# A change to a kernel

A Trainium2 kernel in raw Bass. Each change is traced through the code before it is run; then its result is given, and at the end why.

## The kernel

This version passes the check below. Parts that the changes do not touch are left out, as marked.

~~~python
import concourse.bass as bass
from concourse import mybir
from contextlib import ExitStack
P = 128
BATCH, SEQ = 4, 256
TOK = BATCH * SEQ
NT = TOK // P
TPB = SEQ // P
HALF = TOK // 2
TPH = NT // 2
E, HID = 8, 256
HB = HID // P
HALVES = ((0, TPH), (TPH, NT))
CHUNKS = ((0, TPH), (TPH, NT - TPB), (NT - TPB, NT))
ORDER = (0, 2, 1)
# ... lines 16 to 18 left out
G = HEADS // HPG
GROUPS = G * BATCH
QUAD = 32
COPIES = 4
SHIFT_ROW = COPIES - 1
ROTATION = 3
TURNED_AT = (2 * G - 1, 3 * G - 1, 4 * G - 1)
WARM_UP = 4
EPS = 1e-5
ATT_SCALE = HD ** -0.5
# ... lines 29 to 35 stand in the diff
    bf16, fp16 = mybir.dt.bfloat16, mybir.dt.float16
    i32, u32 = mybir.dt.int32, mybir.dt.uint32
    ALU = mybir.AluOpType
    ACT = mybir.ActivationFunctionType
    AX = mybir.AxisListType
    stack = ExitStack()
    with stack:
# ... lines 43 to 46 left out
        def plain(ap):
            return ap.bitcast(fp32)
        const = sb("const", [P, N_CONST])
        small = sb("small", [P, N_SMALL])
        ident = const[:, C_ID:C_ID + P]
        ident16 = sb("ident16", [P, P], bf16)
        expo = sb("expo", [P, NT])
        wl = sb("wl", [P, 4, P])
        bl = sb("bl", [P, P])
        wg = sb("wg", [P, E])
        wgs = sb("wgs", [P, 2, E], r32)
# ... lines 58 to 61 left out
        wq = sb("wq", [P, P])
        wk = sb("wk", [P, P])
        wv = sb("wv", [P, P])
        wo = sb("wo", [P, P])
        bo = sb("bo", [P, P])
        fk = sb("fk", [P, P], bf16)
        fb = sb("fb", [P, P], bf16)
        xs = sb("xs", [P, NT, P])
        xn = sb("xn", [P, NT, P])
        xT = sb("xT", [P, 2, TOK], r32)
        ctx = sb("ctx", [P, NT, P])
        ctxT = sb("ctxT", [P, TOK])
# ... lines 74 to 77 left out
        cT = sb("cT", [P, TOK])
        cpT = sb("cpT", [P, TOK])
        att = sb("att", [P, NT, SEQ])
# ... lines 81 to 83 left out
        nmax = sb("nmax", [P, NT])
        rsum = sb("rsum", [P, NT])
        rinv = sb("rinv", [P, NT])
        bsum = sb("bsum", [P, 2])
        cv = sb("cv", [P, NT])
        cw = sb("cw", [P, NT])
        bnmax = sb("bnmax", [BATCH, 1])
        bden = sb("bden", [BATCH, 2])
        bcol = sb("bcol", [P, TPB, BATCH])
        q2c = sb("q2c", [P, BATCH])
        w14 = sb("w14", [P, BATCH, P])
# ... lines 95 to 99 left out
        spare = sb("spare", [P, 1])
# ... lines 101 to 103 left out
        brow, bnorm = rwb[0:BATCH, 1, 0:SEQ], rwb[0:BATCH, 1, SEQ:2 * SEQ]
# ... lines 105 to 129 left out
        rs = sb("rs", [P, 3])
# ... lines 131 to 137 left out
        kq = sb("kq", [P, P], bf16)
        kovf = sb("kovf", [P, P], fp16)
        kv, kr = bl[:, :], rwb[:, 0, P:2 * P]
        res = cT[:, :].rearrange("p (t d) -> p t d", t=NT)
        lone = {i: stack.enter_context(nc.psum_tensor(f"bank{i}", [P, 512], fp32)) for i in (0, 1, 2, 7)}
# ... lines 143 to 148 stand in the diff
        def turning(m):
            return (2 - m) % ROTATION
        def score_bank(m, r):
            if m == 0 and r < HPG - 1:
                return 6
            return (turning(m) - (0, 1, 0, 2)[r]) % ROTATION
        def turn_bank(b, t):
            return 2 * t if b == BATCH - 1 else 7
        def output_bank(m):
            return m - (GROUPS - 2) if m >= GROUPS - 2 else 7
        def y_bank(n):
# ... lines 160 to 168 stand in the diff
           y_ps y_w y_out y_scaled y_added x3T_ps x3T_s q_ps q_hi q_lo bo_added
          s1_ps s1_max mT_ps qa_s s2_ps p_s v_s pv_ps o_ev oT_ps den_s ao_s aoT_ps aoT_ev wo_ps x3_s
          rs_s kv_s kovf_s fv_s q_s ovf_s f_s r_s r_pool nmr_s xq_s fT_ps fT_ev f_ps y_s
          yz_s out_s""".split()
        S = {n: sem(n) for n in names}
        block = stack.enter_context(nc.Block())
        @block.sync
        def _(sp):
# ... lines 177 to 189 stand in the diff
                    sp.dma_start(out[c:P:COPIES, g, :], plain(x[g * QUAD:(g + 1) * QUAD, n, cols]))\
                        .then_inc(S[f"staged{g}"], 16)
            sp.wait_ge(S["w12_hi"], E)
            sp.wait_ge(S["w12_lo"], E)
            sp.dma_start(kstage[SHIFT_ROW:P:COPIES, :, :], fixed_d).then_inc(S["fixed"], 16)
            sp.wait_ge(S["k_hi"], 1)
            sp.wait_ge(S["k_lo"], 1)
            for g in range(G):
                copied(kstage, kx, g, (0, 0, 1), slice(0, TOK))
            sp.wait_ge(S["q_hi"], 1)
            sp.wait_ge(S["q_lo"], 1)
            sp.wait_ge(S["kst_s"], G)
            for g in range(G):
                copied(qstage[0], qx, g, (0, 1, 0), slice(0, HALF))
            sp.wait_ge(S["y_ps"], UNITS)
            sp.dma_start(qstage[1][SHIFT_ROW:P:COPIES, :, :], fixed_d[:, :, 0:HALF]).then_inc(S["fixed"], 16)
            sp.wait_ge(S["q_hi"], 2)
            sp.wait_ge(S["q_lo"], 2)
            sp.wait_ge(S["qst_s"], G)
# ... lines 209 to 215 left out
        def _(pool):
            pool.memset(expo[:, :], -0.5)
            pool.memset(negm[:, :, :, :], 0.0)
            pool.memset(vones[:, :, :, :], 0.0).then_inc(S["v_zero"], 1)
            pool.wait_ge(S["v_zero"], 1)
            pool.memset(vones[:, :, :, HD:HD + 1], 1.0).then_inc(S["setup"], 1)
            def inverse_deviation(n, part, span):
                tiles = slice(*span)
                pool.wait_ge(S["var_s"], 2 * (n - 1) + part + 1)
                pool.tensor_tensor(rstd[:, tiles], vpe[:, tiles], expo[:, tiles], ALU.pow).then_inc(S["rstd_s"], 1)
                pool.wait_ge(S["rstd_s"], 2 * (n - 1) + part + 1)
            pool.wait_ge(S["setup"], 1)
            for h in range(2):
                inverse_deviation(1, h, HALVES[h])
            pool.wait_ge(S["ld_bl"], 16)
            for h in range(2):
                tiles = slice(*HALVES[h])
                pool.wait_ge(S["ln1"], HALVES[h][1])
# ... lines 234 to 254 stand in the diff
                pool.tensor_scalar(nmr[:, tiles], mv[:, tiles, 0], -1.0, None, ALU.mult).then_inc(S["nm3"], 1)
                pool.wait_ge(S["nm3"], part + 1)
                pool.tensor_tensor(nmr[:, tiles], nmr[:, tiles], rstd[:, tiles], ALU.mult).then_inc(S["mr3"], 1)
                pool.wait_ge(S["mr3"], part + 1)
            pool.wait_ge(S["k_hi"], 1)
            pool.tensor_tensor(kx[:, 1, :], kraw[:, :], plain(kx[:, 0, :]), ALU.subtract).then_inc(S["k_lo"], 1)
            deviation_and_shift(0)
            def stacked(g, to, stage, count, done):
                pool.wait_ge(S[f"staged{g}"], 16 * (COPIES - 1) * count)
                pool.tensor_copy(to, stage[:, g, :]).then_inc(S[done], 1)
            pool.wait_ge(S["fixed"], 16)
            for g in range(G):
                stacked(g, kst[:, g, :], kstage, 1, "kst_s")
            pool.wait_ge(S["uv_ps"], HB * (E + G))
            for g in range(G):
                stacked(g, qst[:, g, 0:HALF], qstage[0], 2, "qst_s")
            def values(b, first):
                if not first:
                    pool.wait_ge(S["pv_ps"], G * b)
                pool.wait_ge(S["v_ev"], 2)
                src = vall[:, TPB * b:TPB * (b + 1), :]
                pool.tensor_copy(vones[:, :, :, 0:HD], src.rearrange("p t (h d) -> p t h d", h=HEADS))\
                    .then_inc(S["v_s"], 1)
                pool.wait_ge(S["v_s"], b + 1)
            def add_bias(h):
                tiles = slice(*HALVES[h])
# ... lines 281 to 285 left out
            def weigh_copied(n):
                e, k = n % E, (n - LAST) % 2
                tiles = slice(*HALVES[n // E])
# ... lines 289 to 304 left out
            pool.wait_ge(S["fixed"], 2 * 16)
# ... lines 306 to 313 left out
            pool.tensor_tensor(fq[:, cols], fv[:, cols], fe[:, cols], ALU.add).then_inc(S["r_pool"], 1)
            inverse_deviation(4, 2, CHUNKS[2])
        @block.scalar
        def _(act):
            act.dma_start(const[:, :], const_d).then_inc(S["ld_const"], 16)
            act.dma_start(small[:, :], small_d).then_inc(S["ld_small"], 16)
            act.dma_start(wc, wc_d).then_inc(S["ld_wc"], 16)
            act.dma_start(bl[:, :], bl_d).then_inc(S["ld_bl"], 16)
            act.dma_start(wg[:, :], wg_d).then_inc(S["ld_wg"], 16)
# ... lines 323 to 339 stand in the diff
                    act.copy(w12[:, e, 0, :], w12raw[:, e, :]).then_inc(S["w12_hi"], 1)
            def turned(b):
                act.wait_ge(S["aT_ps"], b + 1)
                act.copy(attT[:, b, :, :], bk[2 + b][:, :]).then_inc(S["aT_ev2"], 1)
# ... lines 344 to 384 stand in the diff
            def normed_hi(h):
                act.wait_ge(S["xT_ps"], h + 1)
                act.copy(xT[:, 0, h * HALF:(h + 1) * HALF], bk[4 + h][:, :]).then_inc(S["xT_hi"], 1)
            def keys_out(h):
# ... lines 389 to 400 stand in the diff
                    act.activation(silus[:, k, :], bk[2 * k][:, :], ACT.Silu).then_inc(S["silu_s"], 1)
            def third_scaled(t):
                act.wait_ge(S["mr3"], t // TPH + 1)
                act.activation(xn[:, t, :], xs[:, t, :], ACT.Identity, scale=rstd[:, t:t + 1],
                               bias=nmr[:, t:t + 1]).then_inc(S["ln3"], 1)
            def logits_out(h):
                act.wait_ge(S["logitT_ps"], h + 1)
                act.copy(logitT[:, h * HALF:(h + 1) * HALF], bk[6][0:E, :]).then_inc(S["logitT_ev"], 1)
            def gap_tanh(h):
                tiles = slice(*HALVES[h])
                act.wait_ge(S["gap_s"], h + 1)
                act.activation(gap[:, 1, tiles], gap[:, 0, tiles], ACT.Tanh, scale=0.5).then_inc(S["gap_tanh"], 1)
# ... lines 413 to 416 left out
            def queries_hi(h):
                act.wait_ge(S["q_ps"], h + 1)
                act.copy(qx[:, 0, h * HALF:(h + 1) * HALF], bk[7][:, :]).then_inc(S["q_hi"], 1)
# ... lines 420 to 441 left out
            def act_group(m):
# ... lines 443 to 456 left out
                if m == 2:
                    for t in range(*HALVES[1]):
                        third_scaled(t)
                if m >= 2:
                    o_copy(m - 1)
# ... lines 462 to 475 stand in the diff
                    for t in range(*HALVES[0]):
                        third_scaled(t)
                if n == E + 3:
                    third_turned(0, TPH, 6, 0)
            act.activation(spare[:, :], const[:, C_ZERO:C_ZERO + 1], ACT.Exp)
# ... lines 481 to 483 left out
            def chunk_norm(c):
                act.wait_ge(S["nmr_s"], 1)
                for t in range(*CHUNKS[c]):
                    act.activation(f16[:, t * P:(t + 1) * P], xs[:, t, :], ACT.Identity, scale=rstd[:, t:t + 1],
                                   bias=nmr[:, t:t + 1]).then_inc(S["ln4_act"], 1)
            def chunk_v(c):
                cols = slice(CHUNKS[c][0] * P, CHUNKS[c][1] * P)
                if c == 1:
                    act.wait_ge(S["ln4_act"], TPB)
                else:
                    act.wait_ge(S["ln4"], TPH + TPB * (c // 2))
# ... lines 495 to 504 left out
            def chunk_scaled(c):
                cols = slice(CHUNKS[c][0] * P, CHUNKS[c][1] * P)
                act.wait_ge(S["f_ps"], ORDER.index(c) + 1)
                act.activation(yb[:, cols], bk[3 + c][:, 0:(CHUNKS[c][1] - CHUNKS[c][0]) * P], ACT.Copy,
                               scale=rs[:, 2:3]).then_inc(S["y_s"], 1)
# ... lines 510 to 525 left out
        def _(dve):
            def moments(n, span, ready):
# ... lines 528 to 532 left out
                for t in range(*span):
                    dve.wait_ge(S["stats_s"], NT * (n - 1) + t + 1)
                    dve.bn_aggr(mv[:, t, :], stats[:, t, :]).then_inc(S["mean_s"], 1)
                variance(n, span)
            def variance(n, span):
                dve.wait_ge(S["mean_s"], NT * (n - 1) + span[1])
                dve.tensor_scalar(vpe[:, slice(*span)], mv[:, slice(*span), 1], EPS, None, ALU.add)\
                    .then_inc(S["var_s"], 1)
            def scaled(n, part, span, out=xn):
                dve.wait_ge(S["mean_s"], NT * (n - 1) + span[1])
                dve.wait_ge(S["rstd_s"], 2 * (n - 1) + part + 1)
                for t in range(*span):
                    dve.tensor_scalar(out[:, t, :], xs[:, t, :], mv[:, t, 0:1], rstd[:, t:t + 1],
                                      ALU.subtract, ALU.mult).then_inc(S[f"ln{n}"], 1)
            def norm(n, ready):
                for h in range(2):
                    moments(n, HALVES[h], ready)
# ... lines 550 to 558 stand in the diff
                                  AX.X, ALU.max, negate=True).then_inc(S["s_max"], 1)
            def inverse_sum(b):
# ... lines 561 to 568 stand in the diff
                for t in tiles:
                    dve.tensor_tensor_reduce(ccT[:, t * P:(t + 1) * P], xn[:, t, :], wc, 1.0, 0.0, ALU.mult, ALU.add,
                                             cw[:, t:t + 1]).then_inc(S["cw_s"], 1)
# ... lines 572 to 610 stand in the diff
                    .then_inc(S["f_s"], 1)
                dve.wait_ge(S["f_s"], base + 1)
                dve.tensor_scalar(e, e, 2.0 ** -6, 1.5 * 2.0 ** 20, ALU.max, ALU.mult).then_inc(S["f_s"], 1)
                dve.wait_ge(S["f_s"], base + 2)
            def round_to_power(v, e, q, base):
                dve.tensor_tensor(q, v, e, ALU.add).then_inc(S["r_s"], 1)
                dve.wait_ge(S["r_s"], base + 1)
                dve.tensor_tensor(q, q, e, ALU.subtract).then_inc(S["q_s"], 1)
            def overflowed(dst, q, ovf, q_s, q_count, ovf_s, count):
                dve.wait_ge(S[q_s], q_count)
                dve.wait_ge(S[ovf_s], count)
                dve.scalar_tensor_tensor(dst, ovf, 0.0, q, ALU.mult, ALU.add).then_inc(S["xq_s"], 1)
            def product(h):
# ... lines 624 to 643 stand in the diff
                                  bk[4 + h][:, :].rearrange("p (t d) -> p t d", t=TPH), ALU.add)\
                    .then_inc(S["z_add"], 1)
            def added_moments(h):
                moments(2, HALVES[h], lambda t: dve.wait_ge(S["z_add"], h + 1))
            def normed_lo(h):
                cols = slice(h * HALF, (h + 1) * HALF)
# ... lines 650 to 663 stand in the diff
                dve.tensor_copy(logit[:, tiles, :], bk[7][:, 0:TPH * E].rearrange("p (t e) -> p t e", t=TPH))\
                    .then_inc(S["logit_ev"], 1)
                dve.wait_ge(S["logit_ev"], h + 1)
                for t in range(*HALVES[h]):
                    dve.max(top[:, t, :], logit[:, t, :]).then_inc(S["top_s"], 1)
                dve.wait_ge(S["top_s"], TPH * (h + 1))
                dve.tensor_copy(leader, top[:, tiles, 0]).then_inc(S["route_s"], 1)
# ... lines 671 to 673 left out
            def routing(h):
                tiles = slice(*HALVES[h])
# ... lines 676 to 679 left out
                dve.tensor_copy(topf, topi[:, tiles, 0:2]).then_inc(S["route_s"], 1)
# ... lines 681 to 731 left out
            def maxima(m, *pieces):
                for r in pieces:
# ... lines 734 to 736 left out
                    c0 = SHIFT_ROW + QUAD * r
# ... lines 738 to 747 left out
            def normalise(b, t):
                bank = bk[turn_bank(b, t)]
# ... lines 750 to 762 left out
            def dve_group(m):
# ... lines 764 to 783 left out
                if m == GROUPS - 1:
                    moments(4, CHUNKS[0], lambda t: dve.wait_ge(S["x3_s"], t // TPB + 1))
                    add_attention(b - 1, slice(TPB * (b - 1), TPB * b))
# ... lines 787 to 796 stand in the diff
                if n == UNITS - 2:
                    dve.wait_ge(S["setup"], 1)
                if n >= UNITS - 2:
# ... lines 800 to 808 left out
            def chunk_out(c):
                cols = slice(CHUNKS[c][0] * P, CHUNKS[c][1] * P)
                tiles = slice(*CHUNKS[c])
# ... lines 812 to 819 left out
            def shift(c):
                tiles = slice(*CHUNKS[c])
# ... lines 822 to 831 left out
                    dve.tensor_tensor(fq[:, cols], fq[:, cols], fe[:, cols], ALU.subtract).then_inc(S["q_s"], 1)
                else:
                    round_to_power(fv[:, cols], fe[:, cols], fq[:, cols], ORDER.index(c))
            def chunk_overflowed(c):
                cols = slice(CHUNKS[c][0] * P, CHUNKS[c][1] * P)
                count = ORDER.index(c) + 1
# ... lines 838 to 859 left out
        def _(pe):
# ... lines 861 to 863 left out
                return pe.matmul(out, w[1], x[0], start=False, stop=stop)
            def turn(ln, out, bank, h):
                for t in range(TPH):
# ... lines 867 to 875 stand in the diff
            pe.wait_ge(S["setup"], 1)
            for _ in range(WARM_UP):
                pe.matmul(bk[7][:, 0:SEQ], negm[:, 0, 0, :], negm[:, 1, :, :].rearrange("p t c -> p (t c)"),
# ... lines 879 to 893 stand in the diff
                        ins = pe.transpose(bk[2 + b][:, q * SEQ + t * P:q * SEQ + (t + 1) * P],
# ... lines 895 to 947 stand in the diff
                    cols = slice(tile * P, (tile + 1) * P)
                    pe.matmul(out, c2qT[:, cols], wl[:, 1, :], start=t == 0, stop=False)
                    pe.matmul(out, ccT[:, cols], wl[:, 2, :], start=False, stop=False)
            def contexted(h):
                for t in range(TPH):
                    tile = h * TPH + t
                    pe.wait_ge(S["w14_s"], tile // TPB + 1)
# ... lines 955 to 981 stand in the diff
                    pe.wait_ge(S["logitT_ev"], 1)
                cols = slice(h * HALF, (h + 1) * HALF)
                ins = three(bk[6][0:E, :], (wgs[:, 0, :], wgs[:, 1, :]), (xT[:, 0, cols], xT[:, 1, cols]), True, True)
# ... lines 985 to 994 left out
            def up(n, blocks=range(HB)):
                h, e = n // E, n % E
                pe.wait_ge(S["w12_lo"], e + 1)
                cols = slice(h * HALF, (h + 1) * HALF)
                x = (xT[:, 0, cols], xT[:, 1, cols])
                for k in blocks:
                    if n == 0 and k == 1:
                        pe.wait_ge(S["k_out"], 2)
                    for w, used in enumerate(("silu_s", "hid_s")):
                        if n > 0:
                            pe.wait_ge(S[used], HB * (n - 1) + k + 1)
                        c0 = w * HID + k * P
                        ins = three(bk[2 * k + w][:, :], (w12[:, e, 0, c0:c0 + P], w12[:, e, 1, c0:c0 + P]),
                                    x, True, True)
                    ins.then_inc(S["uv_ps"], 1)
            def down(n):
# ... lines 1011 to 1019 left out
                for t in range(TPH):
                    rows = slice(t * P, (t + 1) * P)
# ... lines 1022 to 1029 left out
            def scores(m, r):
# ... lines 1031 to 1046 left out
                rows, c0 = slice(QUAD * r, QUAD * (r + 1)), b * SEQ
# ... lines 1048 to 1059 left out
            def shifted_scores(m):
# ... lines 1061 to 1064 left out
                g, c0 = m % G, m // G * SEQ
                for t in range(TPB):
                    for j in range(HPG):
                        if m > 0 and t == 0 and j % 2 == 0:
                            pe.wait_ge(S["p_s"], 2 * (m - 1) + j // 2 + 1)
                        rows = slice(QUAD * j, QUAD * (j + 1))
# ... lines 1071 to 1074 left out
            def outputs(m):
                bank = output_bank(m)
# ... lines 1077 to 1129 left out
            def pe_group(m):
# ... lines 1131 to 1153 left out
                    bank7_free(m)
                    outputs(m - 1)
                if final:
                    output_layer(BATCH - 2)
# ... lines 1158 to 1169 stand in the diff
                up(n)
                if n == 4:
                    logits_turned(1)
                if n == UNITS - 5:
                    turn("ln3", "x3T_ps", 6, 0)
# ... lines 1175 to 1204 left out
            def chunk_turn(c):
                pe.wait_ge(S["xq_s"], ORDER.index(c) + 2)
                for t in range(*CHUNKS[c]):
                    c0 = (t - CHUNKS[c][0]) * P // 2
# ... lines 1209 to 1211 left out
            def chunk_product(c):
                pe.wait_ge(S["fT_ev"], ORDER.index(c) + 1)
                for t in range(*CHUNKS[c]):
                    c0 = (t - CHUNKS[c][0]) * P
# ... lines 1216 to 1225 left out
def kernel(**inputs):
# ... lines 1227 to 1231 left out
    def rows(v):
        return np.ascontiguousarray(np.broadcast_to(v.reshape(1, -1), (P, v.size)))
    def tiles(v):
        return np.ascontiguousarray(v.reshape(NT, P, P).transpose(1, 0, 2))
    fixed = np.zeros((QUAD, G, TOK), np.float32)
    fixed[::HD] = 1.0
    const = np.zeros((P, N_CONST), np.float32)
    const[:, C_IOTA:C_IOTA + E] = np.arange(E)
    const[:, C_ID:C_ID + P] = np.eye(P)
# ... lines 1241 to 1247 stand in the diff
        "wl": np.ascontiguousarray(a["L0_xattn_W_l"].T.reshape(4, P, P).transpose(1, 0, 2)),
        "bl": rows(a["L0_xattn_b_l"]), "wg": a["L0_ffn_Wg"],
        "w12": np.ascontiguousarray(np.concatenate([a["L0_ffn_W1"], a["L0_ffn_W2"]], axis=2).transpose(1, 0, 2)),
        "w3": np.ascontiguousarray(a["L0_ffn_W3"].reshape(E, HB, P, P).transpose(2, 0, 1, 3).reshape(P, E, HB * P)),
        "wq": a["L1_xattn_W_q"], "wk": a["L1_xattn_W_k"], "wv": a["L1_xattn_W_v"], "wo": a["L1_xattn_W_o"],
        "bo": rows(a["L1_xattn_b_o"]), "fixed": fixed, "fk": a["L1_ffn_kernel"], "fb": rows(a["L1_ffn_bias"]),
# ... lines 1254 to 1261 left out
~~~

## The check

Each version is built for the chip and then run in the instruction-level simulator with its race detector on. The run must end, and the outputs must be finite and agree with the reference within bounds. A version can fail by a data race, a semaphore race, a deadlock, NaN or inf, wrong values, a read of memory that it has not written, or a refusal by the build. The simulator fills memory that was never written with NaN and refuses most reads of bytes that still belong to an earlier tile.

## Change 1, to the kernel above

~~~diff
--- before.py
+++ after.py
@@ -29,7 +29,7 @@
 C_IOTA, C_ID = 0, E
 C_ZERO = C_IOTA
 N_CONST = C_ID + P
-S_WCQ, S_WQ, S_B, S_SIN, S_SK, N_SMALL = 0, 1, 2, 5, 6, 7
+S_WCQ, S_WQ, S_B, S_SIN, S_SK, S_WC, N_SMALL = 0, 1, 2, 5, 6, 7, 8
 def build(nc, x_d, ctx_d, ctxT_d, small_d, wc_d, const_d, wl_d, bl_d, wg_d, w12_d, w3_d,
           wq_d, wk_d, wv_d, wo_d, bo_d, fixed_d, fk_d, fb_d, out_d):
     fp32, r32 = mybir.dt.float32, mybir.dt.float32r
@@ -143,6 +143,7 @@
         pair = [stack.enter_context(nc.psum_tensor(f"banks{i}{i + 1}", [P, 1024], fp32)) for i in (3, 5)]
         bk = [lone[i] if i in lone else pair[(i - 3) // 2][:, 512 * ((i - 3) % 2):512 * ((i - 3) % 2 + 1)]
               for i in range(8)]
+        dots = bk[7][:, 24:24 + TPH]
         leader = bk[7][:, 64:64 + TPH]
         topf, shares = (bk[7][:, c0:c0 + 2 * TPH].rearrange("p (t r) -> p t r", r=2) for c0 in (72, 80))
         second = bk[7][:, P:P + TPH * E].rearrange("p (t e) -> p t e", t=TPH)
@@ -160,9 +161,9 @@
             return 7 if n >= UNITS - 2 else 4 + n % 2
         LAST = UNITS - 3
         names = """
-          ld_x0 ld_x1 ld_ctx ld_const ld_small ld_wc ld_fk ld_bl ld_wl ld_wg ld_w12 ld_w3 ld_att stored setup ident16_s v_zero w12_hi w12_lo k_ps k_out k_hi k_lo fixed staged0 staged1 staged2 staged3 kst_s qst_s
+          ld_x0 ld_x1 ld_ctx ld_ctxT ld_const ld_small ld_wc ld_fk ld_bl ld_wl ld_wg ld_w12 ld_w3 ld_att stored setup ident16_s v_zero w12_hi w12_lo k_ps k_out k_hi k_lo fixed staged0 staged1 staged2 staged3 kst_s qst_s
           wg_hi wg_lo v_ps v_ev bl_added stats_s var_s mean_s rstd_s ln1     ln2
-            nm3 mr3 ln3     ln4 ln4_act cT_ps cT_ev cT_ev2 cpT_ev cw_s wl0_ps s_ps s_max s_exp s_rinv s_norm s_norm2 aT_ps
+            nm3 mr3 ln3     ln4 ln4_act cT_ps cT_ev cpT_ev cpT_ev2 cw_s wl0_ps s_ps s_max s_exp s_rinv s_norm aT_ps
           aT_ev aT_ev2 c2q_ps c2q_ev cc_ev bsum_s cv_s row_ps row_max row_exp row_inv row_norm bcol_ps bcol_ev q2c_ps q2c_ev
           w14_s z_ps z_add xT_ps xT_hi xT_lo logitT_ps logitT_ev logit_ps logit_ev top_s topi_s gap_s gap_tanh
           route_s uv_ps silu_s hid_s
@@ -177,13 +178,17 @@
             for h in range(2):
                 tiles = slice(*HALVES[h])
                 sp.dma_start(xs[:, tiles, :], x_d[:, tiles, :]).then_inc(S[f"ld_x{h}"], 16)
-            sp.dma_start(ctxT[:, :], ctxT_d).then_inc(S["ld_ctx"], 16)
+            sp.dma_start(ctxT[:, :], ctxT_d).then_inc(S["ld_ctxT"], 16)
             sp.dma_start(ctx[:, :, :], ctx_d).then_inc(S["ld_ctx"], 16)
             sp.dma_start(wl[:, :, :], wl_d).then_inc(S["ld_wl"], 16)
+            for dst, src in ((wq[:, :], wq_d), (wk[:, :], wk_d), (wv[:, :], wv_d), (wo[:, :], wo_d), (bo[:, :], bo_d),
+                             (fb[:, :], fb_d)):
+                sp.dma_start(dst, src).then_inc(S["ld_att"], 16)
             sp.wait_ge(S["ld_x1"], 16)
             sp.wait_ge(S["ld_const"], 16)
             sp.dma_start(w12raw, w12_d).then_inc(S["ld_w12"], 16)
-            sp.wait_ge(S["ld_ctx"], 32)
+            sp.wait_ge(S["ld_ctxT"], 16)
+            sp.wait_ge(S["ld_ctx"], 16)
             sp.dma_start(w3raw, w3_d).then_inc(S["ld_w3"], 16)
             def copied(out, x, g, parts, cols):
                 for c, n in enumerate(parts):
@@ -234,21 +239,16 @@
                 pool.tensor_tensor(xs[:, tiles, :], xs[:, tiles, :],
                                    bl[:, :].unsqueeze(1).broadcast_to([P, TPH, P]), ALU.add)\
                     .then_inc(S["bl_added"], 1)
-            for b in range(BATCH):
-                t = TPB * b + 1
-                pool.wait_ge(S["s_rinv"], b + 1)
-                pool.tensor_tensor(att[:, t, :], att[:, t, :], rinv[:, t:t + 1].broadcast_to([P, SEQ]), ALU.mult)\
-                    .then_inc(S["s_norm2"], 1)
             def w12_lo(*experts):
                 for e in experts:
                     pool.wait_ge(S["w12_hi"], e + 1)
                     pool.tensor_tensor(w12[:, e, 1, :], w12raw[:, e, :], plain(w12[:, e, 0, :]), ALU.subtract)\
                         .then_inc(S["w12_lo"], 1)
-            w12_lo(0, 1, 2, 3, 4)
+            w12_lo(0, 1, 2)
             for h in range(2):
                 inverse_deviation(2, h, HALVES[h])
             pool.wait_ge(S["ln2"], NT)
-            w12_lo(5, 6, 7)
+            w12_lo(3, 4, 5, 6, 7)
             def deviation_and_shift(part):
                 tiles = slice(*HALVES[part])
                 inverse_deviation(3, part, HALVES[part])
@@ -323,17 +323,14 @@
             act.dma_start(fk[:, :], fk_d).then_inc(S["ld_fk"], 16)
             act.wait_ge(S["ld_const"], 16)
             act.copy(ident16[:, :], ident).then_inc(S["ident16_s"], 1)
-            for dst, src in ((wq[:, :], wq_d), (wk[:, :], wk_d), (wv[:, :], wv_d), (wo[:, :], wo_d), (bo[:, :], bo_d),
-                             (fb[:, :], fb_d)):
-                act.dma_start(dst, src).then_inc(S["ld_att"], 16)
             act.wait_ge(S["ld_small"], 16)
-            for h in range(2):
-                cols = slice(h * HALF, (h + 1) * HALF)
-                act.wait_ge(S["cT_ps"], h + 1)
-                act.activation(cpT[:, cols], bk[h][:, :], ACT.Identity, scale=small[:, S_WCQ:S_WCQ + 1],
-                               bias=small[:, S_WQ:S_WQ + 1]).then_inc(S["cpT_ev"], 1)
-                if h == 0:
-                    act.copy(cT[:, cols], bk[h][:, :]).then_inc(S["cT_ev"], 1)
+            act.wait_ge(S["cT_ps"], 1)
+            act.activation(cpT[:, 0:HALF], bk[0][:, :], ACT.Identity, scale=small[:, S_WCQ:S_WCQ + 1],
+                           bias=small[:, S_WQ:S_WQ + 1]).then_inc(S["cpT_ev"], 1)
+            def keep(h):
+                if h == 1:
+                    act.wait_ge(S["cpT_ev2"], 1)
+                act.copy(cT[:, h * HALF:(h + 1) * HALF], bk[h][:, :]).then_inc(S["cT_ev"], 1)
             def w12_hi(*experts):
                 act.wait_ge(S["ld_w12"], 16)
                 for e in experts:
@@ -344,41 +341,34 @@
             def query_context(h):
                 act.wait_ge(S["c2q_ps"], h + 1)
                 act.copy(c2qT[:, h * HALF:(h + 1) * HALF], bk[h][:, :]).then_inc(S["c2q_ev"], 1)
-            for t in range(NT):
-                act.wait_ge(S["s_max"], t // TPB + 1)
-                c0 = (t % TPB) * SEQ
-                act.activation(att[:, t, :], bk[2 + t // TPB][:, c0:c0 + SEQ], ACT.Exp,
-                               bias=nmax[:, t:t + 1], accum_out=rsum[:, t:t + 1]).then_inc(S["s_exp"], 1)
+            def weights(*tiles):
+                for t in tiles:
+                    act.wait_ge(S["s_max"], t // TPB + 1)
+                    c0 = (t % TPB) * SEQ
+                    act.activation(att[:, t, :], bk[2 + t // TPB][:, c0:c0 + SEQ], ACT.Exp,
+                                   bias=nmax[:, t:t + 1], accum_out=rsum[:, t:t + 1]).then_inc(S["s_exp"], 1)
+            keep(0)
+            weights(0, 1, 2, 3)
+            keep(1)
+            weights(4, 5, 6)
+            act.wait_ge(S["row_max"], 1)
+            act.activation(brow, bk[6][0:BATCH, 0:SEQ], ACT.Exp, bias=bnmax[:, :], accum_out=bden[:, 0:1])\
+                .then_inc(S["row_exp"], 1)
+            weights(7)
+            w12_hi(0)
+            query_context(0)
+            turned(2)
             act.wait_ge(S["ld_fk"], 16)
             act.wait_ge(S["rs_s"], 2)
             act.wait_ge(S["bl_added"], 2)
             act.activation(kv, fk[:, :], ACT.Copy, scale=rs[:, 1:2]).then_inc(S["kv_s"], 1)
-            turned(1)
-            w12_hi(0)
-            turned(2)
-            query_context(0)
-            act.wait_ge(S["row_max"], 1)
-            act.activation(brow, bk[6][0:BATCH, 0:SEQ], ACT.Exp, bias=bnmax[:, :], accum_out=bden[:, 0:1])\
-                .then_inc(S["row_exp"], 1)
+            w12_hi(1)
             turned(3)
-            act.wait_ge(S["row_inv"], 1)
-            act.activation(bnorm, brow, ACT.Copy, scale=bden[:, 1:2]).then_inc(S["row_norm"], 1)
-            w12_hi(1)
-            act.wait_ge(S["bcol_ps"], 1)
-            act.copy(bcol[:, :, :], bk[7][:, 0:TPB * BATCH].rearrange("p (t b) -> p t b", t=TPB))\
-                .then_inc(S["bcol_ev"], 1)
-            query_context(1)
+            act.activation(spare[:, :], const[:, C_ZERO:C_ZERO + 1], ACT.Silu)
+            w12_hi(2)
             act.wait_ge(S["ld_wg"], 16)
             act.copy(wgs[:, 0, :], wg[:, :]).then_inc(S["wg_hi"], 1)
-            w12_hi(2)
-            act.wait_ge(S["q2c_ps"], 1)
-            act.copy(q2c[:, :], bk[7][:, 16:16 + BATCH]).then_inc(S["q2c_ev"], 1)
-            w12_hi(3, 4, 5)
-            act.wait_ge(S["q_s"], 1)
-            act.activation(kovf[:, :], kr, ACT.Copy, scale=144.0).then_inc(S["kovf_s"], 1)
-            w12_hi(6, 7)
-            act.activation(spare[:, :], const[:, C_ZERO:C_ZERO + 1], ACT.Silu)
-            act.wait_ge(S["ld_att"], 6 * 16)
+            query_context(1)
             def values_out(h):
                 act.wait_ge(S["v_ps"], h + 1)
                 act.copy(vall[:, h * TPH:(h + 1) * TPH, :], bk[6 + h][:, :]).then_inc(S["v_ev"], 1)
@@ -389,12 +379,10 @@
                 act.wait_ge(S["k_ps"], h + 1)
                 act.copy(kraw[:, h * HALF:(h + 1) * HALF], bk[2 + h][:, :]).then_inc(S["k_out"], 1)
             keys_out(0)
-            values_out(0)
-            values_out(1)
+            keys_out(1)
             normed_hi(0)
-            keys_out(1)
-            def gates(n, first):
-                for k in range(HB):
+            def gates(n, first, blocks=range(HB)):
+                for k in blocks:
                     act.wait_ge(S["uv_ps"], HB * n + k + 1)
                     if not first:
                         act.wait_ge(S["hid_s"], HB * (n - 1) + k + 1)
@@ -462,14 +450,25 @@
             for n in range(UNITS):
                 if n == 4:
                     logits_out(1)
-                gates(n, n == 0)
+                if n == 1:
+                    gates(n, False, (0,))
+                    normed_hi(1)
+                    logits_out(0)
+                    gates(n, False, (1,))
+                else:
+                    gates(n, n == 0)
                 if n == UNITS - 4:
                     queries_hi(0)
                 if n == 2:
                     act.copy(kx[:, 0, :], kraw[:, :]).then_inc(S["k_hi"], 1)
                 if n == 0:
-                    normed_hi(1)
-                    logits_out(0)
+                    values_out(0)
+                    values_out(1)
+                    w12_hi(3)
+                    act.wait_ge(S["q_s"], 1)
+                    act.activation(kovf[:, :], kr, ACT.Copy, scale=144.0).then_inc(S["kovf_s"], 1)
+                if n in (2, 3):
+                    w12_hi(2 * n, 2 * n + 1)
                 if n in (1, 5):
                     gap_tanh(n // 5)
                 if n == E + 2:
@@ -550,9 +549,11 @@
                 for h in range(2):
                     scaled(n, h, HALVES[h])
             norm(1, lambda t: dve.wait_ge(S[f"ld_x{t // TPH}"], 16))
-            def keep(h):
-                dve.wait_ge(S["cpT_ev"], h + 1)
-                dve.tensor_copy(cT[:, h * HALF:(h + 1) * HALF], bk[h][:, :]).then_inc(S["cT_ev2"], 1)
+            def projected():
+                dve.wait_ge(S["cT_ps"], 2)
+                dve.wait_ge(S["ld_small"], 16)
+                dve.tensor_scalar(cpT[:, HALF:TOK], bk[1][:, :], small[:, S_WCQ:S_WCQ + 1], small[:, S_WQ:S_WQ + 1],
+                                  ALU.mult, ALU.add).then_inc(S["cpT_ev2"], 1)
             def score_max(b):
                 dve.wait_ge(S["s_ps"], b + 1)
                 dve.tensor_reduce(nmax[:, TPB * b:TPB * (b + 1)], bk[2 + b][:, :].rearrange("p (t q) -> p t q", t=TPB),
@@ -561,8 +562,9 @@
                 dve.wait_ge(S["s_exp"], TPB * (b + 1))
                 dve.reciprocal(rinv[:, TPB * b:TPB * (b + 1)], rsum[:, TPB * b:TPB * (b + 1)]).then_inc(S["s_rinv"], 1)
                 dve.wait_ge(S["s_rinv"], b + 1)
-                dve.tensor_scalar(att[:, TPB * b, :], att[:, TPB * b, :], rinv[:, TPB * b:TPB * b + 1], None, ALU.mult)\
-                    .then_inc(S["s_norm"], 1)
+                for t in range(TPB * b, TPB * (b + 1)):
+                    dve.tensor_scalar(att[:, t, :], att[:, t, :], rinv[:, t:t + 1], None, ALU.mult)\
+                        .then_inc(S["s_norm"], 1)
             def weighed(*tiles):
                 dve.wait_ge(S["ln1"], NT)
                 dve.wait_ge(S["ld_wc"], 16)
@@ -572,39 +574,48 @@
             def turned(b):
                 dve.wait_ge(S["aT_ps"], b + 1)
                 dve.tensor_copy(attT[:, b, :, :], bk[2 + b][:, :]).then_inc(S["aT_ev"], 1)
-            dve.wait_ge(S["ld_small"], 16)
-            dve.tensor_tensor(bsum[:, 0:1], small[:, S_B:S_B + 1], small[:, S_B + 1:S_B + 2], ALU.add)\
-                .then_inc(S["bsum_s"], 1)
-            dve.wait_ge(S["bsum_s"], 1)
-            dve.tensor_tensor(bsum[:, 1:2], bsum[:, 0:1], small[:, S_B + 2:S_B + 3], ALU.add)\
-                .then_inc(S["bsum_s"], 1)
-            dve.reciprocal(rs[:, 0:2], small[:, S_SIN:S_SIN + 2]).then_inc(S["rs_s"], 1)
-            dve.tensor_tensor(rs[:, 2:3], small[:, S_SIN:S_SIN + 1], small[:, S_SK:S_SK + 1], ALU.mult)\
-                .then_inc(S["rs_s"], 1)
+            def scalars():
+                dve.wait_ge(S["ld_small"], 16)
+                dve.tensor_tensor(bsum[:, 0:1], small[:, S_B:S_B + 1], small[:, S_B + 1:S_B + 2], ALU.add)\
+                    .then_inc(S["bsum_s"], 1)
+                dve.reciprocal(rs[:, 0:2], small[:, S_SIN:S_SIN + 2]).then_inc(S["rs_s"], 1)
+                dve.tensor_tensor(rs[:, 2:3], small[:, S_SIN:S_SIN + 1], small[:, S_SK:S_SK + 1], ALU.mult)\
+                    .then_inc(S["rs_s"], 1)
+                dve.wait_ge(S["bsum_s"], 1)
+                dve.tensor_tensor(bsum[:, 1:2], bsum[:, 0:1], small[:, S_B + 2:S_B + 3], ALU.add)\
+                    .then_inc(S["bsum_s"], 1)
+            weighed(4, 5, 6)
             score_max(0)
-            keep(1)
+            weighed(7)
             score_max(1)
-            weighed(0, 1)
+            projected()
+            inverse_sum(0)
+            inverse_sum(1)
             score_max(2)
-            inverse_sum(0)
+            scalars()
             score_max(3)
-            inverse_sum(1)
-            weighed(2)
-            inverse_sum(2)
-            turned(0)
-            weighed(3, 4, 5)
-            inverse_sum(3)
-            weighed(6, 7)
-            dve.wait_ge(S["cw_s"], NT)
+            dve.wait_ge(S["cw_s"], TPH)
+            dve.wait_ge(S["wl0_ps"], 1)
             dve.wait_ge(S["s_max"], BATCH)
             dve.wait_ge(S["bsum_s"], 2)
-            dve.scalar_tensor_tensor(cv[:, :], cw[:, :], bsum[:, 1:2], nmax[:, :], ALU.add, ALU.subtract)\
-                .then_inc(S["cv_s"], 1)
+            for h, dot in enumerate((dots, cw[:, TPH:NT])):
+                tiles = slice(*HALVES[h])
+                dve.scalar_tensor_tensor(cv[:, tiles], dot, bsum[:, 1:2], nmax[:, tiles], ALU.add, ALU.subtract)\
+                    .then_inc(S["cv_s"], 1)
+            turned(0)
             dve.wait_ge(S["row_ps"], 1)
             dve.tensor_reduce(bnmax[:, :], bk[6][0:BATCH, 0:SEQ], AX.X, ALU.max, negate=True)\
                 .then_inc(S["row_max"], 1)
+            turned(1)
+            inverse_sum(2)
             dve.wait_ge(S["row_exp"], 1)
             dve.reciprocal(bden[:, 1:2], bden[:, 0:1]).then_inc(S["row_inv"], 1)
+            dve.wait_ge(S["row_inv"], 1)
+            dve.tensor_scalar(bnorm, brow, bden[:, 1:2], None, ALU.mult).then_inc(S["row_norm"], 1)
+            inverse_sum(3)
+            dve.wait_ge(S["bcol_ps"], 1)
+            dve.tensor_copy(bcol[:, :, :], bk[7][:, 0:TPB * BATCH].rearrange("p (t b) -> p t b", t=TPB))\
+                .then_inc(S["bcol_ev"], 1)
             def power_of_two(v, e, scaled_s, count, base):
                 dve.wait_ge(S[scaled_s], count)
                 dve.tensor_scalar(e.bitcast(i32), v.bitcast(i32), 0x7F800000, None, ALU.bitwise_and)\
@@ -624,20 +635,16 @@
                 cols = slice(h * HALF, (h + 1) * HALF)
                 dve.wait_ge(S["c2q_ev"], h + 1)
                 dve.tensor_tensor(ccT[:, cols], bk[h][:, :], cT[:, cols], ALU.mult).then_inc(S["cc_ev"], 1)
-            product(0)
+            def keyed_weights(h):
+                dve.wait_ge(S["q2c_ps"], h + 1)
+                dve.wait_ge(S["ld_wl"], 16)
+                cols = slice(2 * h, 2 * h + 2)
+                dve.tensor_copy(q2c[:, cols], bk[7][:, 16 + 2 * h:18 + 2 * h]).then_inc(S["q2c_ev"], 1)
+                dve.wait_ge(S["q2c_ev"], h + 1)
+                for b in range(2 * h, 2 * h + 2):
+                    dve.scalar_tensor_tensor(w14[:, b, :], wl[:, 3, :], q2c[:, b:b + 1], bk[7][:, SEQ:SEQ + P], ALU.mult,
+                                             ALU.add).then_inc(S["w14_s"], 1)
             ke = bk[6][:, SEQ:SEQ + P]
-            power_of_two(kv, ke, "kv_s", 1, 0)
-            round_to_power(kv, ke, kr, 0)
-            product(1)
-            dve.wait_ge(S["q2c_ev"], 1)
-            dve.wait_ge(S["wl0_ps"], 1)
-            dve.wait_ge(S["ld_wl"], 16)
-            for b in range(BATCH):
-                dve.scalar_tensor_tensor(w14[:, b, :], wl[:, 3, :], q2c[:, b:b + 1], bk[7][:, SEQ:SEQ + P], ALU.mult,
-                                         ALU.add).then_inc(S["w14_s"], 1)
-            dve.wait_ge(S["wg_hi"], 1)
-            dve.tensor_tensor(wgs[:, 1, :], wg[:, :], plain(wgs[:, 0, :]), ALU.subtract).then_inc(S["wg_lo"], 1)
-            dve.wait_ge(S["bl_added"], 2)
             def context_added(h):
                 dve.wait_ge(S["z_ps"], h + 1)
                 dve.tensor_tensor(xs[:, h * TPH:(h + 1) * TPH, :], xs[:, h * TPH:(h + 1) * TPH, :],
@@ -650,14 +657,21 @@
                 dve.wait_ge(S["xT_hi"], h + 1)
                 dve.tensor_tensor(xT[:, 1, cols], bk[4 + h][:, :], plain(xT[:, 0, cols]), ALU.subtract)\
                     .then_inc(S["xT_lo"], 1)
+            product(0)
+            keyed_weights(0)
+            dve.wait_ge(S["bl_added"], 2)
             context_added(0)
             added_moments(0)
+            keyed_weights(1)
+            product(1)
+            scaled(2, 0, HALVES[0])
+            dve.wait_ge(S["wg_hi"], 1)
+            dve.tensor_tensor(wgs[:, 1, :], wg[:, :], plain(wgs[:, 0, :]), ALU.subtract).then_inc(S["wg_lo"], 1)
+            normed_lo(0)
+            power_of_two(kv, ke, "kv_s", 1, 0)
+            round_to_power(kv, ke, kr, 0)
             context_added(1)
-            scaled(2, 0, HALVES[0])
             added_moments(1)
-            normed_lo(0)
-            scaled(2, 1, HALVES[1])
-            overflowed(kq[:, :], kr, kovf[:, :], "q_s", 1, "kovf_s", 1)
             def leaders(h):
                 tiles = slice(*HALVES[h])
                 dve.wait_ge(S["logit_ps"], h + 1)
@@ -787,10 +801,13 @@
             for n in range(UNITS):
                 hidden(n)
                 if n == 0:
+                    scaled(2, 1, HALVES[1])
+                if n == 1:
                     normed_lo(1)
-                if n in (0, 4):
+                    overflowed(kq[:, :], kr, kovf[:, :], "q_s", 1, "kovf_s", 1)
+                if n in (1, 4):
                     leaders(n // 4)
-                if n in (1, 5):
+                if n in (2, 5):
                     routing(n // 5)
                 if n == UNITS - 4:
                     queries_lo(0)
@@ -867,9 +884,6 @@
                     pe.wait_ge(S[ln], h * TPH + t + 1)
                     ins = pe.transpose(bk[bank][:, t * P:(t + 1) * P], xn[:, h * TPH + t, :], ident)
                 ins.then_inc(S[out], 1)
-            def keep_warm(bank, count):
-                for _ in range(count):
-                    pe.matmul(bk[bank][:, 0:P], ident, ident, start=True, stop=True)
             def fill(bank, count):
                 for _ in range(count):
                     pe.matmul(bk[bank][:, :], xT[:, 0, 0:P], xT[:, 0, 0:HALF], start=True, stop=True)
@@ -879,15 +893,14 @@
                           start=True, stop=True)
             pe.wait_ge(S["ld_const"], 16)
             def scores_of(b):
-                pe.wait_ge(S["cpT_ev"], b // 2 + 1)
+                pe.wait_ge(S["cpT_ev" if b < 2 else "cpT_ev2"], 1)
                 for t in range(TPB):
                     tile = b * TPB + t
                     ins = pe.matmul(bk[2 + b][:, t * SEQ:(t + 1) * SEQ], cpT[:, tile * P:(tile + 1) * P],
                                     ctxT[:, b * SEQ:(b + 1) * SEQ], start=True, stop=True)
                 ins.then_inc(S["s_ps"], 1)
             def attention_turned(b):
-                pe.wait_ge(S["s_norm"], b + 1)
-                pe.wait_ge(S["s_norm2"], b + 1)
+                pe.wait_ge(S["s_norm"], TPB * (b + 1))
                 for t in range(TPB):
                     tile = b * TPB + t
                     for q in range(TPB):
@@ -895,53 +908,49 @@
                                            att[:, tile, q * P:(q + 1) * P], ident)
                 ins.then_inc(S["aT_ps"], 1)
             turn("ln1", "cT_ps", 0, 0)
-            pe.wait_ge(S["ld_ctx"], 32)
+            pe.wait_ge(S["ld_ctxT"], 16)
             scores_of(0)
+            scores_of(1)
             turn("ln1", "cT_ps", 1, 1)
-            for b in range(1, BATCH):
-                scores_of(b)
+            pe.wait_ge(S["cT_ev"], 1)
+            for t in range(TPH):
+                pe.matmul(dots[:, t:t + 1], cT[:, t * P:(t + 1) * P], small[:, S_WC:S_WC + 1], start=True, stop=True)
+            scores_of(2)
+            scores_of(3)
             pe.wait_ge(S["ld_wl"], 16)
             pe.matmul(bk[7][:, SEQ:SEQ + P], ident, wl[:, 0, :], start=True, stop=True).then_inc(S["wl0_ps"], 1)
             def context_to_query(b):
-                if b == 0:
-                    pe.wait_ge(S["aT_ev"], 1)
+                if b < 2:
+                    pe.wait_ge(S["aT_ev"], b + 1)
                 else:
-                    pe.wait_ge(S["aT_ev2"], b)
-                pe.wait_ge(S["cT_ev"], 1)
-                if b > 1:
-                    pe.wait_ge(S["cT_ev2"], 1)
+                    pe.wait_ge(S["aT_ev2"], b - 1)
+                pe.wait_ge(S["cT_ev"], b // 2 + 1)
+                pe.wait_ge(S["ld_ctx"], 16)
                 for q in range(TPB):
                     ins = pe.matmul(bk[b // 2][:, (b % 2) * SEQ:(b % 2 + 1) * SEQ], ctx[:, b * TPB + q, :],
                                     attT[:, b, q, :], start=q == 0, stop=q == TPB - 1)
                 if b % 2:
                     ins.then_inc(S["c2q_ps"], 1)
-            keep_warm(6, 5)
-            attention_turned(0)
-            keep_warm(6, 3)
-            attention_turned(1)
-            keep_warm(6, 3)
-            attention_turned(2)
-            context_to_query(0)
-            context_to_query(1)
             def project_keys(h):
                 ins = pe.matmul(bk[2 + h][:, :], wk[:, :], ctxT[:, h * HALF:(h + 1) * HALF], start=True, stop=True)
                 ins.then_inc(S["k_ps"], 1)
-            pe.wait_ge(S["ld_att"], 6 * 16)
-            project_keys(0)
-            pe.wait_ge(S["cv_s"], 1)
+            attention_turned(0)
+            pe.wait_ge(S["cv_s"], 2)
             for t in range(TPB):
                 ins = pe.matmul(bk[6][0:BATCH, t * P:(t + 1) * P], cv[:, t:NT:TPB], ident, start=True, stop=True)
             ins.then_inc(S["row_ps"], 1)
-            attention_turned(3)
-            context_to_query(2)
-            context_to_query(3)
+            attention_turned(1)
+            context_to_query(0)
+            context_to_query(1)
             pe.wait_ge(S["row_norm"], 1)
             for t in range(TPB):
                 ins = pe.transpose(bk[7][:, t * BATCH:(t + 1) * BATCH], bnorm[:, t * P:(t + 1) * P],
                                    ident[0:BATCH, 0:BATCH])
             ins.then_inc(S["bcol_ps"], 1)
+            attention_turned(2)
             def queried(h, tiles=range(TPH)):
                 pe.wait_ge(S["cc_ev"], h + 1)
+                pe.wait_ge(S["aT_ev2"], h + 1)
                 for t in tiles:
                     tile = h * TPH + t
                     out = bk[4 + h][:, t * P:(t + 1) * P]
@@ -955,27 +964,36 @@
                     ins = pe.matmul(bk[4 + h][:, t * P:(t + 1) * P], cT[:, tile * P:(tile + 1) * P],
                                     w14[:, tile // TPB, :], start=False, stop=t == TPH - 1)
                 ins.then_inc(S["z_ps"], 1)
-            queried(0, range(0, 2))
-            pe.wait_ge(S["bcol_ev"], 1)
-            for b in range(BATCH):
-                for t in range(TPB):
-                    ins = pe.matmul(bk[7][:, 16 + b:17 + b], xn[:, b * TPB + t, :], bcol[:, t, b:b + 1],
-                                    start=t == 0, stop=t == TPB - 1)
-            ins.then_inc(S["q2c_ps"], 1)
-            queried(0, range(2, TPH))
-            contexted(0)
-            queried(1)
-            contexted(1)
-            pe.wait_ge(S["ld_att"], 6 * 16)
-            pe.wait_ge(S["q_s"], 1)
-            for h in range(2):
+            def batch_keys(h):
+                pe.wait_ge(S["bcol_ev"], 1)
+                if h == 1:
+                    pe.wait_ge(S["w14_s"], 2)
+                for b in range(2 * h, 2 * h + 2):
+                    for t in range(TPB):
+                        ins = pe.matmul(bk[7][:, 16 + b:17 + b], xn[:, b * TPB + t, :], bcol[:, t, b:b + 1],
+                                        start=t == 0, stop=t == TPB - 1)
+                ins.then_inc(S["q2c_ps"], 1)
+            def values(h):
+                pe.wait_ge(S["q_s"], 1)
                 for t in range(TPH):
                     tile = h * TPH + t
                     ins = pe.matmul(bk[6 + h][:, t * P:(t + 1) * P], ctxT[:, tile * P:(tile + 1) * P], wv[:, :],
                                     start=True, stop=True)
                 ins.then_inc(S["v_ps"], 1)
+            batch_keys(0)
+            queried(0)
+            contexted(0)
+            batch_keys(1)
+            attention_turned(3)
+            context_to_query(2)
+            context_to_query(3)
+            pe.wait_ge(S["ld_att"], 6 * 16)
+            project_keys(0)
+            project_keys(1)
+            queried(1, range(0, 2))
             turn("ln2", "xT_ps", 4, 0)
-            project_keys(1)
+            queried(1, range(2, TPH))
+            contexted(1)
             def logits(h):
                 pe.wait_ge(S["wg_lo"], 1)
                 if h == 1:
@@ -1158,12 +1176,14 @@
                     fill(2, 2)
             pe.wait_ge(S["xT_lo"], 1)
             up(0)
+            values(0)
+            values(1)
+            up(1, (0,))
             turn("ln2", "xT_ps", 5, 1)
             pe.wait_ge(S["v_ev"], 2)
             logits(0)
-            up(1, (0,))
+            up(1, (1,))
             logits_turned(0)
-            up(1, (1,))
             for n in range(2, UNITS):
                 if n == 3:
                     pe.wait_ge(S["xT_lo"], 2)
@@ -1241,7 +1261,7 @@
     small = np.concatenate(
         [a["L0_xattn_w_cq"].reshape(P, 1), a["L0_xattn_w_q"].reshape(P, 1),
          rows(a["L0_xattn_b_cq"]), rows(a["L0_xattn_b_c"]), rows(a["L0_xattn_b_q"]),
-         rows(a["L1_ffn_input_scale"]), rows(a["L1_ffn_kernel_scale"])], axis=1)
+         rows(a["L1_ffn_input_scale"]), rows(a["L1_ffn_kernel_scale"]), a["L0_xattn_w_c"].reshape(P, 1)], axis=1)
     arrays = {
         "x": tiles(a["x"]), "ctx": tiles(a["ctx_1024"]), "ctxT": np.ascontiguousarray(a["ctx_1024"].reshape(TOK, P).T),
         "small": small, "wc": rows(a["L0_xattn_w_c"]), "const": const,
~~~

### Trace

1. The diff, hunk by hunk.
 - `small` gains column S_WC = 7, N_SMALL = 8, and the host concatenation gains `w_c`.
 - `dots` = bank 7 columns 24:28.
 - Semaphores: `ld_ctxT` and `cpT_ev2` are new; `cT_ev2` and `s_norm2` go.
 - sync: ctxT signals `ld_ctxT`, and the six `ld_att` loads move here from scalar.
 - pool: the `att` normalising loop goes, and the `w12_lo` calls are regrouped.
 - scalar: half 1 of `cpT` leaves; `keep`, `weights`, `row_exp`, `w12_hi`, `turned`, `values_out` and `normed_hi(1)` are reordered.
 - vector: `projected`, both `att` tiles, `bnorm`, `bcol`, `q2c` and the w14 halves come here; `cw` is computed only for tiles 4..7.
 - tensor: `dots` matmuls, a new order, `batch_keys` and `values`.

2. Width of `small`. Columns are w_cq (0), w_q (1), three biases (2,3,4), S_SIN 5, S_SK 6, w_c 7. If the two scales are size-1 arrays, `rows` gives one column each, total 8, which matches N_SMALL. Vector reads `S_SIN:S_SIN+2` as before.

3. Does the tensor engine wait for `small` before the `dots` matmuls? It waits `cT_ev` >= 1. That comes from scalar's `keep(0)`, behind scalar's own `ld_small` wait at 16. The increment therefore follows the load; the order is transitive through scalar. `cT` half 0 is written by that same copy. `dots` column t = cT tile t transposed times w_c, with cT laid out [feature, token], so it gives 128 token dots: the same quantity as `cw`.

4. Bank 7 before `dots`. Warm-up matmuls write 0:256 on the same engine, earlier. `dots` columns 24:28 use start=True each, in one bank; each is a single closed matmul, so clearing bits harms nothing. The wl0 matmul to 256:384 follows with `wl0_ps`. Vector reads `dots` after `wl0_ps` >= 1; the Trainium skill's tensor page says matmuls complete in program order, so `dots` has landed. The next tensor write to bank 7 is `bcol`, after `row_norm`, which vector raises after the cv ops. Columns 0:8 and 24:28 do not overlap, and the bank is quiet.

5. `cv`. h=0 uses `dots`, h=1 uses cw 4:8; `cw_s` reaches 4 from `weighed(4,5,6)` and `weighed(7)`, and TPH = 4. Two increments; tensor waits `cv_s` >= 2. The old `cw_s` wait was NT. `weighed` writes `ccT` as a discard, later overwritten by `product` on vector; h=0 columns are untouched by discards, while h=1's `product(1)` follows `cw_s` >= 4.

6. `cpT`. Half 0: scalar, `cpT_ev`. Half 1: vector reads bank 1 after `cT_ps` >= 2 and raises `cpT_ev2`. `keep(1)` on scalar reads bank 1 after `cpT_ev2`, so the engines do not collide. `scores_of(2)` waits `cpT_ev2`. Scalar order is keep(0), weights 0..3, keep(1). Vector reaches `projected` after score_max(0) and score_max(1), which need scores 0 and 1, both issued before turn 1. Weights 0..3 need `s_max` 2. No cycle so far.

7. Early cycle check. Vector after `projected`: `inverse_sum(0)` needs `s_exp` 2, `inverse_sum(1)` needs 4, both from weights 0..3. `score_max(2)` needs `s_ps` 3, from tensor after `cT_ev` 1. Tensor then does wl0 and `attention_turned(0)`, needing `s_norm` 2. It waits `cv_s` 2, from vector after `score_max(3)`, and row_ps follows. Vector `turned(0)` needs `aT_ps` 1, already issued before the cv wait. Scalar weights 4..6 then wait `row_max`, which vector raises after `row_ps`. Tensor `attention_turned(1)` needs `s_norm` 4, done. Vector `turned(1)`, then `inverse_sum(2)` needs `s_exp` 6: tiles 4,5 come before the `row_max` wait. `row_exp` follows, then `bnorm`, `inverse_sum(3)` needs `s_exp` 8 from weights(7), then `bcol_ps`.

8. Tensor: `attention_turned(1)`, context_to_query(0) needs `aT_ev` 1, `cT_ev` 1; (1) needs `aT_ev` 2. It writes bank 0, whose readers scalar `cpT` and `keep(0)` precede `cT_ev` 1. Then `row_norm` and `bcol`, `attention_turned(2)` needs `s_norm` 6, done by `inverse_sum(2)`. `batch_keys(0)` needs `bcol_ev`. Bank 2 + b is written over by transposes after the exponentials that fed `s_norm`; ordered.

9. `attention_turned(2)` raises `aT_ps` 3. Scalar: w12_hi(0), query_context(0), turned(2) at `aT_ps` 3. Increment: `aT_ev2` 1. context_to_query(2) waits b-1 = 1 and (3) waits 2. Vector's `aT_ev` reaches 2. `queried(0)` waits `aT_ev2` 1 before bank 4; `queried(1)` waits 2 before bank 5, so the attT evacuations of banks 4 and 5 precede the writes. `attention_turned(3)` needs `s_norm` 8: done.

10. Vector then: `product(0)` needs `c2q_ev` 1; `keyed_weights(0)` needs `q2c_ps` 1, from `batch_keys(0)`. Does `batch_keys(1)` collide with vector's bank 7 reads? It waits `w14_s` 2, after both w14 ops of half 0, which read bank 7 column 256:384. Groups use start per column in one bank; each closes before the next starts, and columns 256:384 keep their data since the Trainium skill's PSUM page says only bits are cleared. Scalar no longer reads bank 7 here. `keyed_weights(1)` waits `q2c_ps` 2, then writes `w14_s` 3 and 4. `contexted` waits tile//2+1: tiles 0..3 need 1, 2; tiles 4..7 need 3, 4.

11. Before `keyed_weights(1)`, vector does `context_added(0)`, needing `z_ps` 1 from contexted(0), and `added_moments(0)`. Tensor issues contexted(0) before batch_keys(1), which needs only `bcol_ev` 1 and `w14_s` 2. No cycle. `product(1)` needs `c2q_ev` 2: scalar `query_context(1)` follows turned(3), w12_hi(2) and wg. Scalar's `kv` needs `bl_added` 2 and `rs_s` 2, both available. `kv` overwrites `bl`, whose pool reads end at `bl_added` 2.

12. `rwb`: `brow`/`bnorm` occupy `rwb[0:4,1,...]` and `kr` is `rwb[:,0,128:256]`; row index 1 against 0, disjoint.
 `ke` is bank 6 column 256:384, written by vector in `power_of_two`. Bank 6's tensor user was `row_ps`, consumed by `row_exp`, before. `values(0)` writes bank 6 after `q_s` 1, the last `ke` read in `round_to_power`. But `overflowed` writes `kq` later from `kr` and `kovf`, not `ke`. Closed.

13. `values(1)` writes bank 7: were its readers done? `q_s` 1 is raised after both `keyed_weights` on vector. Does a same-engine queue suffice for completion? Vector is a strict FIFO on the skill's architecture pages, and `q_s` follows several waits on later results, so earlier bank 7 reads are finished.

14. Bank 0 and 2 for `up(0)`: up uses banks 0..3 (2k+w). Bank 0/1 hold c2q, read by `query_context` and `product`. `up(0)` waits `xT_lo` 1, after product(0) and product(1) on vector; `query_context(1)` on scalar precedes `c2q_ev` 2. Banks 2, 3 hold keys: `k_out` 2 for k = 1. `project_keys(0)` overwrites bank 2, last read by vector `turned(0)`; context_to_query(0) waited `aT_ev` 1, and bank 3 by `aT_ev` 2. Closed.

15. Bank 4: `turn("ln2", 4, 0)` overwrites z half 0, read by `context_added(0)`; it waits `ln2` 1, from `scaled(2,0)`, which follows. Vector `scaled(2,0)` follows `product(1)`, needing `context_to_query(3)`, which precedes. Tensor's `queried(1, 0..1)` needs `cc_ev` 2; fine. contexted(1) then raises `z_ps` 2, and vector reaches `context_added(1)` after `normed_lo(0)`, which needs `xT_hi` 1 from scalar. Scalar: `keys_out(0)`, `keys_out(1)`, `normed_hi(0)`; all available. `queried` splits across the turn in bank 4, while bank 5's accumulation start is at t=0 only; the transpose goes to bank 4. Closed.

16. `rstd` for `scaled(2,...)`: pool `inverse_deviation(2,0)` comes after `w12_lo(0,1,2)`, needing `w12_hi` 3, before query_context(1) on scalar. (2,1) needs `var_s` 4, from `added_moments(1)`. Then pool waits `ln2` 8, from `scaled(2,1)` in vector's n=0 unit, after `hidden(0)`. `w12_lo(3..7)` follows. Is `up(3)` fed? `w12_hi`: (3) in n=0, (4,5) at n=2, (6,7) at n=3, total 8. `up(4)` needs `w12_lo` 5, from `w12_hi` 5 after gates(2).

17. Scalar n=0: gates(0) need `uv_ps` 2, from up(0). `values_out` needs `v_ps` from `values`, after up(0). The `kovf` activation waits `q_s` 1. n=1: gates(1, block 0) needs `uv_ps` 3 from `up(1,(0,))`, which needs `silu_s` and `hid_s` 1. Then `normed_hi(1)` needs `xT_ps` 2 from turn 5, after `ln2` 8 from vector after hidden(0). `logits_out(0)` needs `logits(0)`, which waits `v_ev` 2. Then block 1 of up(1) needs `hid_s` 2. Vector n=1 runs hidden(1) first, which needs silu of block 1; scalar reaches it after `logits_out(0)`, which needs only tensor. `normed_lo(1)` comes after. No cycle. Bank 5 is read by scalar, then by vector after `xT_hi` 2. Tensor's down(0) to bank 4 is not shown early; n=3 waits `xT_lo` 2, raised in vector's n=1.

18. `leaders(0)` moves to n=1: needs `logit_ps` 1 from `logits_turned(0)` after up(1). It writes `leader` into bank 7 after `v_ev`. `routing(0)` at n=2 follows; scalar's `gap_tanh(0)` at n=1 waits `gap_s` 1. Is `gap_s` raised in `leaders` or in `routing`? The lines left out between decide. If `routing` raised it, scalar at n=1 would stall before gates(2) while vector hidden(2) needs silu(2): a cycle. In the passing code leaders(0) ran at n=0 and routing(0) and gap_tanh(0) at n=1, after gates(1) on scalar and hidden(1) on vector, so neither placement is excluded there. `leaders` ends with `leader` and three lines that include the tail after `route_s`; `second` and `gap` are plausibly there, as the gap needs only `top`.

19. Loads. Vector `weighed` waits `ld_wc`. ctx reading by tensor waits `ld_ctx` 16; w3raw, if it aliases a context buffer, waits both. `w12raw` still waits `ld_x1` and `ld_const`. `ld_att` is still 96 in total; its wait precedes `project_keys`, and the scalar wait that was dropped guarded no scalar read shown. Later readers on other engines stand behind tensor's wait.

20. Weighing. Every traced bank hand-over and wait count closes. The riskiest new access is tensor's `dots` in bank 7 read by vector, closed by `dve.wait_ge(S["wl0_ps"], 1)`. The residue is `gap_s` at n=1 in omitted lines, which would give a hang. The forecast is a pass.

Verdict before the run: it passes the check (chance of passing: 73 in 100).

### Result

The version passed the check.

## Why change 1 passed

A near version failed with a data race:

~~~text
PsumBankConflict: PSUM bank conflict (core 0): PE WRITE(banks34) and the earlier Activation READ(banks34) both use PSUM bank 5, partitions 0-31, and nothing orders them: the earlier instruction is Activation instruction #22 and engine PE is only synchronized with Activation instructions through #21.
Prior Instruction I-295 : ACT TensorCopy wait:S[aT_ps]>=3 out=[dt.float32@attT_set+1024:[[2048, 128], [1, 512]]] in=[dt.float32@banks34_set+512:[[1024, 128], [1, 512]]]  update:S[aT_ev2]++1
[cut]
~~~

From that version to this one:

~~~diff
--- before.py
+++ after.py
@@ -951,4 +951,5 @@
             def queried(h, tiles=range(TPH)):
                 pe.wait_ge(S["cc_ev"], h + 1)
+                pe.wait_ge(S["aT_ev2"], h + 1)
                 for t in tiles:
                     tile = h * TPH + t
~~~

The easiest place to break is the hand-over of `bk[4]` from the attention transposes to the output sums. `attention_turned(2)` writes `bk[4]`, and scalar's `turned(2)` reads it and raises `aT_ev2` to 1. `queried(0)` then writes `bk[4]`. Its other wait, `cc_ev` >= 1, reaches back through `product(0)` only to `query_context(0)`, which scalar issues just before `turned(2)`.

In the earlier order `context_to_query(2)`, with its `aT_ev2` wait, stood ahead of `queried(0)`. The change moves it behind, so `pe.wait_ge(S["aT_ev2"], h + 1)` is now what orders the pair.

The near version lacks only that line. Its message names the Activation read with `aT_ps` >= 3, update `aT_ev2`, source `banks34` at element 512, which is `bk[4]`, and destination offset 1024, which is b = 2. That is `turned(2)`. The PE write is likely the first `queried(0)` matmul, and instruction #21 is likely `query_context(0)`. The message's bank 5 is the checker's number for `bk[4]`.

The rule comes from the message and the Trainium skill's PSUM page: two engines on one bank and quadrant must be ordered. For h = 1, `context_to_query(3)` has already waited `aT_ev2` >= 2.

On a chip. No chip run of this version is shown, and a pass in the simulator leaves that open.

The trace in hindsight. Step 9 decided it: it names the `aT_ev2` counts 1 and 2 before `bk[4]` and `bk[5]`, which is the very line that the near version lacks.

Step 13 is false in "Vector is a strict FIFO on the skill's architecture pages". The PSUM and TensorE pages state it. The bank 7 reads are also closed by `contexted(1)`, which waits `w14_s` up to 7 // 2 + 1 = 4 on the tensor engine before `values(1)`.

Step 18 rested on left-out lines. The run ended, so `gap_s` cannot first be raised in `routing(0)`, which would have stalled scalar before `gates(2)`. Step 1 lists the `w14` halves among what comes to vector. Vector already computed all of `w14` before the change, which only splits that loop in two.

Steps 2 and 19 leaned on an assumed scale size and an unseen `w3raw` alias; no failure appeared there.

To carry over. When matmul blocks are reordered on the tensor engine, check whether a block moved later carried the wait that protected a PSUM bank for a block that now runs before it, and count that semaphore for each half.
